# A change to a kernel

A Trainium2 kernel in raw Bass. Each change is traced through the code before it is run; then its result is given, and at the end why.

## The inputs

From the reference program:

~~~python
kernel_name = 'mk_flamingo_gated_d2_seqx_r8_b06e83'
~~~

The reference program's inputs, by name, type and shape:

~~~text
x: float32 [8, 256, 128]
ctx_1024: float32 [8, 512, 128]
g_xattn: float32 [2]
g_ffn: float32 [2]
L0_xattn_Wq: float32 [128, 128]
L0_xattn_bq: float32 [128]
L0_xattn_Wk: float32 [128, 128]
L0_xattn_bk: float32 [128]
L0_xattn_Wv: float32 [128, 128]
L0_xattn_bv: float32 [128]
L0_xattn_Wo: float32 [128, 128]
L0_xattn_bo: float32 [128]
L0_ffn_gate_w: float32 [8, 128]
L0_ffn_gate_b: float32 [8]
L0_ffn_w1: float32 [8, 512, 128]
L0_ffn_b1: float32 [8, 512]
L0_ffn_w2: float32 [8, 128, 512]
L0_ffn_b2: float32 [8, 128]
L1_xattn_sa_wq: float32 [128, 128]
L1_xattn_sa_bq: float32 [128]
L1_xattn_sa_wk: float32 [128, 128]
L1_xattn_sa_bk: float32 [128]
L1_xattn_sa_wv: float32 [128, 128]
L1_xattn_sa_bv: float32 [128]
L1_xattn_ln1_g: float32 [128]
L1_xattn_ln1_b: float32 [128]
L1_xattn_ca_wq: float32 [128, 128]
L1_xattn_ca_bq: float32 [128]
L1_xattn_ca_wk: float32 [128, 128]
L1_xattn_ca_bk: float32 [128]
L1_xattn_ca_wv: float32 [128, 128]
L1_xattn_ca_bv: float32 [128]
L1_xattn_ln2_g: float32 [128]
L1_xattn_ln2_b: float32 [128]
L1_xattn_fc1_w: float32 [128, 512]
L1_xattn_fc1_b: float32 [512]
L1_xattn_fc2_w: float32 [512, 128]
L1_xattn_fc2_b: float32 [128]
L1_xattn_ln3_g: float32 [128]
L1_xattn_ln3_b: float32 [128]
L1_ffn_g1: float32 [128]
L1_ffn_g2: float32 [128]
L1_ffn_wq: float32 [128, 128]
L1_ffn_wk: float32 [128, 32]
L1_ffn_wv: float32 [128, 32]
L1_ffn_wo: float32 [128, 128]
L1_ffn_gate: float32 [128, 4]
L1_ffn_w1: float32 [4, 128, 384]
L1_ffn_w2: float32 [4, 384, 128]
L1_ffn_w3: float32 [4, 128, 384]
~~~

## The kernel

This version passes the check below. Parts that the changes do not touch are left out, as marked.

~~~python
from contextlib import ExitStack
import numpy as np
import concourse.bass as bass
import concourse.mybir as mybir
from concourse.alu_op_type import AluOpType as ALU
F32 = mybir.dt.float32
BF16 = mybir.dt.bfloat16
ACT = mybir.ActivationFunctionType
AX = mybir.AxisListType
P = 128
D = 128
B = 8
SQ = 256
QT = SQ // P
SC = 512
HEADS = 16
HD = D // HEADS
PARTS = 3
ROWS = PARTS * PARTS * HD
MROW = 96
KROWS = MROW + PARTS
GH = 4
NG = HEADS // GH
VW = 32
SCALE = float(HD) ** -0.5
RING = 8
MAX_AT = 1
TWO_ONES = float(np.array(0x3F803F80, np.uint32).view(np.float32))
PARTS_AT, RES_AT, INPUTS_AT = (0, 4), 4, 12
HALVES = 2
HH = HEADS // HALVES
BIG = -1.0e30
E0, H0 = 8, 512
E1, H1 = 4, 384
HF = 512
BLK = 512
NBLK = B * SQ // BLK
BT = BLK // P
EPS = 1e-5
EPS_RMS = 1.1920928955078125e-07
class Lin:
    def __init__(self, k, m=0):
        self.k, self.m = k, m
    def __add__(self, o):
        return Lin(self.k + o.k, self.m + o.m) if isinstance(o, Lin) else Lin(self.k + o, self.m)
    def __sub__(self, o):
        return self + (-o)
    def __mul__(self, c):
        return Lin(self.k * c, self.m * c)
    def half(self):
        return Lin(self.k // 2, self.m // 2)
    def odd(self):
        return self.k % 2
    def on(self, j):
        return self.k if j is None or self.m == 0 else j * self.m + self.k
class Att:
    def __init__(self, n, name, keys, own_kv, rope, wo, tail):
        self.n, self.name, self.keys, self.own_kv, self.rope, self.wo, self.tail = n, name, keys, own_kv, rope, wo, tail
        self.kt = keys // P
        self.slots = HEADS * self.kt * SQ // 1024
        self.hps = HEADS // self.slots
        self.gs = self.slots // NG
        self.lead = 2 * self.gs + 1
ATTS = [
    Att(0, "att0", SC, False, False, True, "gate"),
    Att(1, "att1", SQ, True, False, False, "affine"),
    Att(2, "att2", SC, False, False, False, "affine"),
    Att(3, "att3", SQ, True, True, True, "rms"),
]
SLOT0 = [sum(a.slots for a in ATTS[:n]) * B for n in range(4)]
IN0 = [sum((1 if a.own_kv else 2) for a in ATTS[:n]) * 16 * B // 2 for n in range(4)]
def att_steps(a, misc0, split_post, last_post=()):
    gs, sl = a.gs, a.slots
    segs = []
    count = [misc0]
    def number(steps, iters):
        uses = sum(s[3] for s in steps)
        out = []
        for kind, b, arg, use in steps:
            out.append((kind, b, arg, Lin(count[0], uses if iters else 0) if use else None))
            count[0] += use
        if iters:
            count[0] += uses * (iters - 1)
        segs.append((iters, out))
    def s_units(b, s, out, u):
        out.append(("S", b, (s, u), 0))
        if u == 1 and s % gs == gs - 1:
            out.append(("maxsplit", b, s // gs, 0))
    def project(b):
        return [("q", b, None, 1), ("k", b, None, 1)]
    def output(b):
        it = {6: [("ctx", b, 0, 1)], 7: [("ctx", b, 1, 1)], 15: [("nT", b, None, 1)]}
        if a.wo:
            it[8] = [("aT", b, None, 1)]
            it[11] = [("proj", b, None, 1)]
            it[14] = [("apply", b, None, 0)]
        else:
            it[8] = [("resid", b, None, 0)]
            it[12] = [("apply", b, None, 0)]
        return it
    def body(b, first, left):
        items = {p: [] for p in range(16)}
        def put(p, *steps):
            items[p] += list(steps)
        put(MAX_AT, ("maxT", b, 1, 1))
        if left >= 1:
            for hf in range(HALVES):
                put(PARTS_AT[hf], ("loadqk", b + 1, hf, 0))
        if not first:
            put(RES_AT, ("loadres", b - 1, None, 0))
        put(MAX_AT + 4, ("maxT", b, 2, 1))
        put(MAX_AT + 8, ("maxT", b, 3, 1))
        if left >= 1:
            put(MAX_AT + 12, ("maxT", b + 1, 0, 1))
        if left >= 2:
            put(2, ("q", b + 2, None, 1), ("qsplit", b + 2, None, 0))
            put(4, ("k", b + 2, None, 1), ("ksplit", b + 2, 0, 0))
            put(5, ("qstore", b + 2, None, 0))
            if a.kt > 2:
                put(9, ("ksplit", b + 2, 1, 0))
            put(10 if a.kt == 2 else 14, ("kstore", b + 2, None, 0))
        if not first:
            for p, st in output(b - 1).items():
                put(p, *st)
        if left >= 1:
            put(10, ("v", b + 1, None, 1))
        if left >= 3:
            put(INPUTS_AT, ("loadin", b + 3, None, 0))
        if b.m == 0 and a.n < 2:
            put(7, ("weights", b, None, 0))
        out = []
        for s in range(sl):
            out.append(("E", b, s, 0))
            t = s + a.lead
            lead = (b, t) if t < sl else (b + 1, t - sl)
            has = t < sl or left >= 1
            if has:
                s_units(*lead, out, 0)
            per = 16 // sl
            out += items[per * s]
            if s >= gs or not first:
                out.append(("AV", b if s >= gs else b - 1, ((s // gs - 1) % NG, s % gs), 0))
            if has:
                s_units(*lead, out, 1)
            if per == 2:
                out += items[per * s + 1]
        return out
    pre = [("loadin", Lin(b), None, 0) for b in range(2)]
    for b in range(2):
        pre += project(Lin(b)) + [("qsplit", Lin(b), None, 0), ("ksplit", Lin(b), 0, 0)]
        if a.kt > 2:
            pre.append(("ksplit", Lin(b), 1, 0))
        if last_post:
            old = [("before", st[1], (st[0], st[2]), st[3]) for st in last_post]
            if b == 0:
                at = len(pre) - 5
                pre[at:] = [pre[at], old[0], pre[at + 1], old[1], pre[at + 2], old[2]] + pre[at + 3:]
            else:
                at = len(pre) - 5
                pre[at:at] = old[3:4]
                pre += old[4:]
        if b == 0:
            pre += [("qstore", Lin(b), None, 0), ("kstore", Lin(b), None, 0), ("loadqk", Lin(0), 0, 0), ("loadqk", Lin(0), 1, 0),
                    ("v", Lin(0), None, 1), ("loadin", Lin(2), None, 0)]
    for s in range(a.lead):
        for u in range(2):
            s_units(Lin(0), s, pre, u)
    pre += [("qstore", Lin(1), None, 0), ("kstore", Lin(1), None, 0), ("maxT", Lin(0), 0, 1)]
    number(pre, None)
    number(body(Lin(0), True, 7), None)
    iters = (B - 4) // 2
    number(body(Lin(1, 2), False, 3) + body(Lin(2, 2), False, 3), iters)
    for b in range(2 * iters + 1, B):
        number(body(Lin(b), False, B - 1 - b), None)
    last = Lin(B - 1)
    post = [st for p, sts in sorted(output(last).items()) for st in sts]
    tail = [("loadres", last, None, 0)] + [("AV", last, (NG - 1, p), 0) for p in range(gs)]
    number(tail if split_post else tail + post, None)
    return segs, post, count[0]
def program(nc, dram, outs):
    es = ExitStack()
    with es:
        def sb(name, shape, dt=F32):
            return es.enter_context(nc.sbuf_tensor(name, shape, dt))
        def sem(name):
            return es.enter_context(nc.semaphore(name))
        def scratch(name, shape, dt=F32):
            return nc.dram_tensor(name, shape, dt, kind="Internal").ap()
        T = B * SQ
        feat = {n: scratch(f"feat_{n}", (P, T)) for n in ("att0", "moe0", "att1", "att2", "ffn", "att3", "moe1")}
        rows = {n: scratch(f"rows_{n}", (T, D)) for n in ("x1", "x2", "z", "y1", "y2", "x3", "z4", "u")}
        rows["x"], rows["out"] = dram["x"], outs[0]
        q_scr = scratch("q_parts", (2, PARTS, P, SQ), BF16)
        k_scr = scratch("k_parts", (2, (2 * PARTS - 1) * P * SC), BF16)
        def k_parts(par, keys):
            rows = k_scr[par][0:(2 * PARTS - 1) * P * keys]
            return rows.rearrange("(t p c) -> t p c", t=2 * PARTS - 1, p=P)
        RES = {"att0": ("x", "x1"), "att1": ("z", "y1"), "att2": ("y1", "y2"), "att3": ("z4", "u")}
        NEXT = {"att0": "moe0", "att1": "att2", "att2": "ffn", "att3": "moe1"}
        e_ps = es.enter_context(nc.psum_tensor("e_ps", [P, 2, 1024], F32))
        s_ps = es.enter_context(nc.psum_tensor("s_ps", [P, 2, 512], F32))
        av_ps = es.enter_context(nc.psum_tensor("av_ps", [P, 512], F32))
        misc = es.enter_context(nc.psum_tensor("misc", [P, 512], F32))
        hid_ps = e_ps[:, :, :].rearrange("p a (b c) -> p (a b) c", b=2)
        ident = sb("ident", [P, P])
        identb = sb("identb", [P, P], BF16)
        wts = sb("wts", [P, 16, D])
        WI = {n: i for i, n in enumerate(("att0_q", "att0_k", "att0_v", "att0_o", "att1_q", "att1_k", "att1_v",
                                          "att2_q", "att2_k", "att2_v", "att3_q", "att3_qs", "att3_k", "att3_ks",
                                          "att3_v", "att3_o"))}
        vecs = sb("vecs", [P, 12, D])
        VI = {n: i for i, n in enumerate(("att0_bo", "att0_bv", "att1_bv", "att2_bv", "att1_g", "att1_b",
                                          "att2_g", "att2_b", "ffn_g", "ffn_b", "g1", "att3_g"))}
        cols = sb("cols", [P, 8])
        CI = {n: i for i, n in enumerate(("att0_q", "att0_k", "att1_q", "att1_k", "att2_q", "att2_k", "fc2_b"))}
        qbias = sb("qbias", [P, 8])
        gates = sb("gates", [P, 4])
        tg = sb("tg", [P, 4])
        GI = {"att0": 0, "ffn": 1, "moe0": 2, "moe1": 3}
        ropes = sb("ropes", [P, 4, SQ])
        mask_f = sb("mask_f", [P, 3, P])
        maskb = sb("maskb", [P, 3, P], BF16)
        nhalf = sb("nhalf", [P, BT])
        epss = sb("epss", [P, 2, BT])
        zeros = sb("zeros", [P, QT, GH])
        zero8 = zeros[:, :, :]
        wbig = sb("wbig", [P, 2 * E0 * H0])
        w1_0 = wbig[:, 0:E0 * H0].rearrange("p (e h) -> p e h", e=E0)
        w2_0 = wbig[:, E0 * H0:2 * E0 * H0].rearrange("p (e t d) -> p e t d", e=E0, t=H0 // P)
        w1_1 = wbig[:, 0:E1 * H1].rearrange("p (e h) -> p e h", e=E1)
        w3_1 = wbig[:, E1 * H1:2 * E1 * H1].rearrange("p (e h) -> p e h", e=E1)
        w2_1 = wbig[:, 2 * E1 * H1:3 * E1 * H1].rearrange("p (e t d) -> p e t d", e=E1, t=H1 // P)
        fc1 = wbig[:, 3 * E1 * H1:3 * E1 * H1 + HF]
        fc2 = wbig[:, 3 * E1 * H1 + HF:3 * E1 * H1 + 2 * HF].rearrange("p (t d) -> p t d", t=HF // P)
        b1_0 = sb("b1_0", [P, E0, H0 // P])
        b2_0 = sb("b2_0", [E0, D])
        gw0 = sb("gw0", [P, E0])
        gb0 = sb("gb0", [P, E0])
        iota = sb("iota", [P, E0])
        sel_f = sb("sel_f", [E0, E0, P])
        sel_b = sb("sel_b", [E0, E0, P], BF16)
        fc1b = sb("fc1b", [P, HF // P])
        gw1 = sb("gw1", [P, E1])
        Kst = sb("Kst", [P, 2, HEADS, SC], BF16)
        Kst2 = Kst[:, :, :, :].rearrange("p a h c -> p a (h c)")
        def k_heads(keys):
            return Kst2[:, :, 0:HEADS * keys].rearrange("p a (h c) -> p a h c", h=HEADS)
        Qst = sb("Qst", [P, 2, HEADS, SQ], BF16)
        Vx = sb("Vx", [P, 2, SC // P, HEADS, VW])
        prob = sb("prob", [P, RING, 1024])
        OT = sb("OT", [P, 2, NG, SQ])
        inT = sb("inT", [P, 2, SQ])
        ctxT = sb("ctxT", [P, 2, SC])
        qk = sb("qk", [P, 3 * SC])
        kf, rk = qk[:, 0:SC], qk[:, SC:2 * SC]
        qf, rq = qk[:, 2 * SC:2 * SC + SQ], qk[:, 2 * SC + SQ:3 * SC]
        qp = sb("qp", [P, PARTS, SQ], BF16)
        kp = sb("kp", [P, PARTS, SC], BF16)
        rt = sb("rt", [P, 2, SQ])
        nmax = sb("nmax", [P, 4, QT, GH])
        mres = sb("mres", [P, 2, QT * GH])
        mparts = sb("mparts", [P, 4, QT, PARTS, GH], BF16)
        mrow = sb("mrow", [PARTS * GH, 2, SQ], BF16)
        rden = sb("rden", [P, HEADS])
        att = sb("att", [P, QT, D])
        aT = sb("aT", [P, SQ])
        res = sb("res", [P, 2, QT, D])
        newres = sb("newres", [P, 2, QT, D])
        normed = sb("normed", [P, 2, QT, D])
        nT = sb("nT", [P, SQ])
        stats = sb("stats", [P, BT, 6])
        mv = sb("mv", [P, BT, 2])
        rin = sb("rin", [P, BT])
        rstd = sb("rstd", [P, BT])
        hid = prob[:, 0:4, :].rearrange("p a (b c) -> p (a b) c", b=2)
        gated = prob[:, 4:8, :].rearrange("p a (b c) -> p (a b) c", b=2)
        fin = sb("fin", [P, 2, BLK])
        fres = OT[:, 0, :, :].rearrange("p a b -> p (a b)").rearrange("p (a t d) -> p a t d", a=2, t=BT)
        fres2 = OT[:, 1, :, :].rearrange("p a b -> p (a b)").rearrange("p (a t d) -> p a t d", a=2, t=BT)
        ft1, ft2, ft3 = (qk[:, SC * n:SC * n + SC].rearrange("p (t d) -> p t d", t=BT) for n in range(3))
        ysb, fT = ctxT[:, 0, :], ctxT[:, 1, :]
        lg = sb("lg", [P, BT, E0])
        lg2 = sb("lg2", [P, BT, E0])
        lg3 = sb("lg3", [P, BT, E0])
        lg4 = sb("lg4", [P, BT, E0])
        oh1 = sb("oh1", [P, BT, E0])
        mx = sb("mx", [P, BT])
        mn = sb("mn", [P, BT])
        ohb = sb("ohb", [P, BT, E0], BF16)
        ohT = sb("ohT", [E0, BLK], BF16)
        ohTf = sb("ohTf", [E0, BLK])
        tmp = sb("tmp", [P, 512])
        const_loaded = sem("const_loaded")
        weights_loaded = sem("weights_loaded")
        operands_set = sem("operands_set")
        consts_made = sem("consts_made")
        in_loaded = [sem("in_loaded0"), sem("in_loaded1")]
        q_stored = [sem("q_stored0"), sem("q_stored1")]
        k_stored = [sem("k_stored0"), sem("k_stored1")]
        qk_loaded = [[sem(f"qk_loaded{par}_{hf}") for hf in range(HALVES)] for par in range(2)]
        rows_landed = [sem("rows_landed0"), sem("rows_landed1")]
        res_loaded = [sem("res_loaded0"), sem("res_loaded1")]
        out_stored = [sem("out_stored0"), sem("out_stored1")]
        s_filled = sem("s_filled")
        s_drained = sem("s_drained")
        e_filled = sem("e_filled")
        probs_ready = sem("probs_ready")
        av_filled = sem("av_filled")
        av_drained = sem("av_drained")
        misc_filled = sem("misc_filled")
        misc_drained = sem("misc_drained")
        q_ready = sem("q_ready")
        k_ready = sem("k_ready")
        q_split = sem("q_split")
        k_split = sem("k_split")
        max_split = sem("max_split")
        stats_ready = sem("stats_ready")
        rstd_ready = sem("rstd_ready")
        norm_ready = sem("norm_ready")
        fin_loaded = [sem("fin_loaded0"), sem("fin_loaded1")]
        f_loaded = [sem("f_loaded0"), sem("f_loaded1")]
        f_stats = sem("f_stats")
        f_rstd = sem("f_rstd")
        f_norm = sem("f_norm")
        gate_ready = sem("gate_ready")
        exp_in = sem("exp_in")
        exp_out = sem("exp_out")
        mask_filled = sem("mask_filled")
        hid_filled = sem("hid_filled")
        hid_ready = sem("hid_ready")
        gated_ready = sem("gated_ready")
        gated_used = sem("gated_used")
        y_filled = sem("y_filled")
        y_ready = sem("y_ready")
        plan = []
        misc_at = 0
        stored_at = 0
        fstat_at = fnorm_at = fload_at = fin_at = 0
        hid_at = mask_at = ga_at = gate_at = yb_at = 0
        order = ["norm0", "att0", "moe0", "att1", "att2", "ffn", "att3", "moe1"]
        atts = {a.name: a for a in ATTS}
        for name in order:
            ph = {"name": name, "misc": misc_at, "stored": stored_at}
            if name in atts:
                ph["att"] = atts[name]
                ph["segs"], post, misc_at = att_steps(atts[name], misc_at, True, post if name == "att2" else ())
                stored_at += 2 * 16 * B // 2
            else:
                if name != "norm0":
                    ph["before"], ph["post"] = plan[-1]["att"], post
                ph.update(fstat=fstat_at, fnorm=fnorm_at, fload=fload_at, fin=fin_at, hid=hid_at, mask=mask_at,
                          ga=ga_at, gate=gate_at, y=yb_at)
                misc_at += len(FF_ORDER[name])
                stored_at += 16 * NBLK // 2 * {"norm0": 1, "moe0": 3, "ffn": 3, "moe1": 1}[name]
                fload_at += 8 * NBLK // 2 * {"norm0": 1, "moe0": 2, "ffn": 4, "moe1": 4}[name]
                fin_at += 16 * NBLK // 2 // (1 + (name == "norm0"))
                fstat_at += NBLK * {"norm0": 1, "moe0": 1, "ffn": 3, "moe1": 0}[name]
                fnorm_at += NBLK * {"norm0": 1, "moe0": 1, "ffn": 1, "moe1": 0}[name]
                hid_at += NBLK * {"norm0": 0, "moe0": E0 * 4, "ffn": 4, "moe1": E1 * 3}[name]
                ga_at += NBLK * {"norm0": 0, "moe0": E0 * 4, "ffn": 0, "moe1": E1 * 3}[name]
                mask_at += NBLK * {"norm0": 0, "moe0": E0, "ffn": 0, "moe1": E1}[name]
                gate_at += NBLK * {"norm0": 0, "moe0": 1, "ffn": 0, "moe1": 1}[name]
                yb_at += NBLK * (name != "norm0")
            plan.append(ph)
        FF = {
# ... lines 366 to 372 left out
        CONSTS = 16 * 6
        WEIGHTS = 16 * 10
# ... lines 375 to 377 left out
        FIRST_BLOCK = {a.n: plan[i - 1]["stored"] + 16 * FF[plan[i - 1]["name"]]["stores"] for a in ATTS
                       for i, p in enumerate(plan) if p["name"] == a.name and plan[i - 1]["name"] in FF}
        V_USE = {}
# ... lines 381 to 386 left out
        def v_made(a, b):
            if (a.name, b.k, b.m) in V_USE:
                return V_USE[(a.name, b.k, b.m)] + 1
            base = V_USE[(a.name, 2, 2)]
            return Lin(base.k + (b.k - 2) * (base.m // 2) + 1, base.m if b.m else 0)
        def post_misc(ph, k):
            key = (("post", k), 0)
            return Lin(ph["misc"] + FF_ORDER[ph["name"]].index(key)) if key in FF_ORDER[ph["name"]] else None
        def post_step(step_fn, ph, k):
            kind, b, arg, use = ph["post"][k]
            step_fn(ph["before"], kind, b, arg, post_misc(ph, k), None)
        def tail_misc(ph, i):
            return FF_ORDER[ph["name"]].index(("nT", i))
        block = es.enter_context(nc.Block())
        def batch_no(a, b):
            return b + B * a.n
        def group_no(a, b, g):
            return (b + B * a.n) * NG + g
        def slot_no(a, b, s):
            return b * a.slots + (SLOT0[a.n] + s)
        def in_count(a, b):
            per = 16 if a.own_kv else 32
            return b.half() * per + (IN0[a.n] + per)
        def value(eng, c, j):
            return c.on(j) if j is None or c.m == 0 else eng.snap(c.on(j))
        def run_att(eng, ph, step_fn):
            for iters, steps in ph["segs"]:
                if iters:
                    with eng.Fori(0, iters) as j:
                        for st in steps:
                            step_fn(ph["att"], st[0], st[1], st[2], st[3], j)
                else:
                    for kind, b, arg, use in steps:
                        if kind == "before":
                            step_fn(ATTS[ph["att"].n - 1], arg[0], b, arg[1], use, None)
                        else:
                            step_fn(ph["att"], kind, b, arg, use, None)
        @block.sync
        def _(sp):
            n_const = [0]
            def const(dst, src):
                sp.dma_start(dst, src).then_inc(const_loaded, 16)
                n_const[0] += 1
            def weight(dst, src):
                sp.dma_start(dst, src).then_inc(weights_loaded, 16)
            count_regs = [sp.alloc_register(f"count{i}") for i in range(2)]
            def early(c, j, i):
                if j is None or c.m == 0:
                    return c.k
                sp.reg_mov(count_regs[i], c.on(j))
                return count_regs[i]
            def load_fin(name, i):
                sp.dma_start(fin[:, i % 2, :], feat[name][:, i * BLK:(i + 1) * BLK]).then_inc(fin_loaded[i % 2], 16)
            def load_block(ph, i):
                name, f = ph["name"], FF[ph["name"]]
                par = i % 2
                if i >= 2 and name != "norm0":
                    sp.wait_ge(out_stored[par], ph["stored"] + 16 * f["stores"] * (i // 2))
                blk = slice(i * BLK, (i + 1) * BLK)
                for dst, src in {"norm0": [(fres if i < 2 else fres2, "x")], "moe0": [(fres, "x1")], "ffn": [(fres, "y2"), (fres2, "x2")],
                                 "moe1": [(fres, "u"), (fres2, "x3")]}[name]:
                    landed = fin_loaded if name == "norm0" and i >= 2 else f_loaded
                    sp.dma_start(dst[:, par, :, :], rows[src][blk, :].rearrange("(t p) d -> p t d", p=P)) \
                        .then_inc(landed[par], 16)
# ... lines 451 to 476 left out
            def store_rows(name, blk, par):
                for src, dst in {"norm0": [], "moe0": [(ft1, "x2"), (ft2, "z")], "ffn": [(ft2, "x3"), (ft3, "z4")],
                                 "moe1": [(ft1, "out")]}[name]:
                    sp.dma_start(rows[dst][blk, :].rearrange("(t p) d -> p t d", p=P), src[:, :, :]) \
                        .then_inc(out_stored[par], 16)
            def att_step(a, kind, b, arg, m, j):
# ... lines 483 to 496 left out
                elif kind == "loadin":
# ... lines 498 to 514 left out
                    if not a.own_kv:
                        sp.dma_start(ctxT[:, par, :], dram["ctxT"][at]).then_inc(in_loaded[par], 16)
                elif kind == "qstore":
                    before = early(n.half() * 96, j, 0)
                    sp.wait_ge(q_split, (n + 1).on(j))
                    if n.m or n.k >= 2:
                        for hf in range(HALVES):
                            sp.wait_ge(qk_loaded[par][hf], before)
                    sp.dma_start(q_scr[par].rearrange("t p c -> p t c"), qp[:, :, :]).then_inc(q_stored[par], 16)
                elif kind == "kstore":
                    sp.wait_ge(k_split, (n + 1).on(j))
                    dst = k_parts(par, a.keys).rearrange("t p c -> p t c")
                    sp.dma_start(dst[:, 0:3, :], kp[:, :, 0:a.keys]).then_inc(k_stored[par], 16)
                    sp.dma_start(dst[:, 3:5, :], kp[:, 0:2, 0:a.keys]).then_inc(k_stored[par], 16)
                elif kind == "loadqk":
                    stored_q = early((n.half() + 1) * 16, j, 0)
                    stored_k = early((n.half() + 1) * 32, j, 1)
                    done = (arg + 1) * a.slots // HALVES
                    if a.name == "att2" and b.m == 0 and b.k < 2:
                        sp.wait_ge(e_filled, SLOT0[a.n])
# ... lines 535 to 610 left out
            def ones_rows():
                po.drain()
                po.memset(Kst[MROW:P, :, :, :].bitcast(F32), TWO_ONES).then_inc(operands_set, 1)
            def split(src, parts, r, c0, c1, sem_in, count, j):
                po.drain()
                po.wait_ge(sem_in, count)
                po.tensor_tensor(r[:, c0:c1], src[:, c0:c1], parts[:, 0, c0:c1], ALU.subtract)
                po.drain()
                po.tensor_copy(parts[:, 1, c0:c1], r[:, c0:c1])
                po.drain()
                return po.tensor_tensor(parts[:, 2, c0:c1], r[:, c0:c1], parts[:, 1, c0:c1], ALU.subtract)
# ... lines 622 to 650 left out
            def rsqrt(t, how):
                if how == 2:
                    po.tensor_tensor(rin[:, 0:t], mv[:, 0:t, 0], mv[:, 0:t, 0], ALU.mult)
                    po.drain()
                    po.tensor_tensor(rin[:, 0:t], rin[:, 0:t], mv[:, 0:t, 1], ALU.add)
                    po.drain()
                    po.tensor_tensor(rin[:, 0:t], rin[:, 0:t], epss[:, 1, 0:t], ALU.add)
                else:
                    po.tensor_tensor(rin[:, 0:t], mv[:, 0:t, 1], epss[:, 0, 0:t], ALU.add)
                po.drain()
                return po.tensor_tensor(rstd[:, 0:t], rin[:, 0:t], nhalf[:, 0:t], ALU.pow)
# ... lines 662 to 790 left out
            def stats_of(src, t):
                ve.drain()
                for i in range(t):
                    ve.bn_stats(stats[:, i, :], src[:, i, :])
                ve.drain()
                for i in range(t):
                    last = ve.bn_aggr(mv[:, i, :], stats[:, i, :])
                return last
            def apply_norm(dst, src, t, rms=False):
                for i in range(t):
                    if rms:
                        last = ve.tensor_scalar(dst[:, i, :], src[:, i, :], rstd[:, i:i + 1], None, ALU.mult)
                    else:
                        last = ve.tensor_scalar(dst[:, i, :], src[:, i, :], mv[:, i, 0:1], rstd[:, i:i + 1],
                                                ALU.subtract, ALU.mult)
                return last
            def over(v, t):
                return vecs[:, VI[v], :].unsqueeze(1).to_broadcast([P, t, D])
# ... lines 809 to 1059 left out
        def _(pe):
            pe.wait_ge(consts_made, 1)
            def take_misc(m, j):
                if m.m or m.k > 0:
                    pe.wait_ge(misc_drained, m.on(j))
            def att_step(a, kind, b, arg, m, j):
# ... lines 1066 to 1070 left out
                if kind == "S":
                    s, u = arg
                    c = slot_no(a, b, s) * 2 + u
                    if u == 0 and s % (a.slots // HALVES) == 0:
                        pe.wait_ge(qk_loaded[par][s // (a.slots // HALVES)], ((n.half() + 1) * 96).on(j))
                    Ks = k_heads(a.keys)
                    if c.m or c.k >= 2:
# ... lines 1078 to 1178 left out
            def ff_block(ph):
                name, f = ph["name"], FF[ph["name"]]
                ybase = {"moe0": 0, "ffn": 1, "moe1": 2}.get(name, 0)
                for kind, i in FF_STEPS[name]:
# ... lines 1183 to 1186 left out
                    if (kind, i) in FF_ORDER[name]:
                        take_misc(Lin(ph["misc"] + FF_ORDER[name].index((kind, i))), None)
                    x = fin[:, par, :]
                    if kind == "nT":
# ... lines 1191 to 1286 left out
    def tail(i):
        if name == "moe1":
            return [("back", i)]
        if name == "moe0":
            return [("back", i), ("tail2", i), ("nT", i)]
        return [("back", i), ("tail2", i), ("tail3", i), ("tail4", i), ("nT", i)]
    def gate(i):
        return [("gate", i), ("choose", i), ("spread", i)] if name != "ffn" else []
# ... lines 1295 to 1325 left out
POST_AT = {"moe0": (2, 5), "ffn": (4, 6), "moe1": (2, 5)}
FF_STEPS = {"norm0": ff_steps("norm0", 0, 0, 0), "moe0": ff_steps("moe0", E0, 4, 4), "ffn": ff_steps("ffn", 1, 4, 4),
            "moe1": ff_steps("moe1", E1, 3, 3)}
POST_USES = {"moe0": (0, 1, 2, 3, 5), "ffn": (0, 1, 4), "moe1": (0, 1, 2, 3, 5)}
FF_ORDER = {n: [s for s in st if s[0] in ("nT", "gate", "spread", "back")
                or (s[0][0] == "post" and s[0][1] in POST_USES[n])] for n, st in FF_STEPS.items()}
def kernel(**inputs):
# ... lines 1333 to 1385 left out
    dram = {n: nc.dram_tensor(f"in_{n}", v.shape, mybir.dt.from_np(v.dtype), kind="ExternalInput").ap()
            for n, v in host.items()}
    out = nc.dram_tensor("out", (B * SQ, D), F32, kind="ExternalOutput").ap()
# ... lines 1389 to 1392 left out
~~~

## The check

Each version is built for the chip and then run in the instruction-level simulator with its race detector on. The run must end, and the outputs must be finite and agree with the reference within bounds. A version can fail by a data race, a semaphore race, a deadlock, NaN or inf, wrong values, a read of memory that it has not written, or a refusal by the build. The simulator fills memory that was never written with NaN and refuses most reads of bytes that still belong to an earlier tile.

## Change 1, to the kernel above

~~~diff
--- before.py
+++ after.py
@@ -26,8 +26,8 @@
 RING = 8
 MAX_AT = 1
 TWO_ONES = float(np.array(0x3F803F80, np.uint32).view(np.float32))
-PARTS_AT, RES_AT, INPUTS_AT = (0, 4), 4, 12
-HALVES = 2
+PARTS_AT, RES_AT, INPUTS_AT = (0, 3, 7, 11), 4, 12
+HALVES = 4
 HH = HEADS // HALVES
 BIG = -1.0e30
 E0, H0 = 8, 512
@@ -160,7 +160,7 @@
                 pre[at:at] = old[3:4]
                 pre += old[4:]
         if b == 0:
-            pre += [("qstore", Lin(b), None, 0), ("kstore", Lin(b), None, 0), ("loadqk", Lin(0), 0, 0), ("loadqk", Lin(0), 1, 0),
+            pre += [("qstore", Lin(b), None, 0), ("kstore", Lin(b), None, 0), *[("loadqk", Lin(0), hf, 0) for hf in range(HALVES)],
                     ("v", Lin(0), None, 1), ("loadin", Lin(2), None, 0)]
     for s in range(a.lead):
         for u in range(2):
~~~

### Trace

1. The hunks in order.
 - Hunk 1: `PARTS_AT` goes from (0, 4) to (0, 3, 7, 11) and `HALVES` from 2 to 4, so `HH` = 16 // 4 = 4 heads. It touches `qk_loaded` (2 × 4 semaphores, not 2 × 2), the loads into `Qst` and `Kst`, the load gate `done`, the store wait loop and the `S` wait.
 - Hunk 2: the prologue's two literal `loadqk` steps become one per `hf` in 0..3.

2. Does every new semaphore exist, and is each part issued once per batch? `qk_loaded = [[sem(...) for hf in range(HALVES)] for par in range(2)]` makes eight uniquely named ones. The printed list stays around sixty, under the 256 the Trainium skill gives per core. `for hf in range(HALVES): put(PARTS_AT[hf], ...)` indexes four entries. Batch 0 comes from the prologue and batch b+1 from body b while `left >= 1`, so batches 1..7 are covered, without repeats.

3. Do divisions stay whole? With 512 keys, `kt` = 4, `slots` = 16, `hps` = 1, `gs` = 4, `lead` = 9. With 256 keys, `slots` = 8, `hps` = 2, `gs` = 2, `lead` = 5. `a.slots // HALVES` is 4 or 2 slots, four heads in each case, equal to `HH`. `done` is 4, 8, 12, 16 or 2, 4, 6, 8. The parts tile 16 heads exactly.

4. Does the count 96 still hold? The wait is `pe.wait_ge(qk_loaded[par][s // (a.slots // HALVES)], ((n.half() + 1) * 96).on(j))`. It is per part, not divided by a part count; the earlier version used 96 for eight heads. The five stored key planes and three query planes fit three windows plus three copies, six DMAs of 16. The `loadqk` DMA lines themselves are left out, so their use of `HH` cannot be read.

5. Does each part arrive before PE needs it without a cycle? In a 16-slot body b, `S` of batch b+1 part 0 begins at s = 7, part 1 at s = 11, part 2 at s = 15, part 3 at s = 3 of body b+1. Loads stand at 0, 3, 7, 11. For 8 slots, `per` = 2: needs are at s = 3, 5, 7 and next body's s = 1, positions 6, 10, 14 and 2; loads again at 0, 3, 7, 11. Each load precedes its need in program order.

6. Can SP stall in front of a later part? Before part 3 stand, among others, `loadres` at 4, `qstore` at 5, possibly max-row work at 1, 5 and 9, and for 8 slots `kstore` at 10, after part 3's predecessors. `maxT(b, 3)` needs scores 12..15 of batch b, produced at s = 3..6, from part 3 loaded in body b-1. PE reaching s = 9 needs only part 0 of b+1, loaded at 0. The projections and splits for b+2 sit at 2, 4, 9, earlier than part 1's first need at 11. For 8 slots, `kstore` at 10 needs a split at 4, while part 2 was issued at 7. No printed cycle appears.

7. Can a moved load overwrite operands still in use? Batch b+1 uses the parity of b-1. All `E` steps of b-1 precede body b on PE, and `done` supplies a per-part gate on `e_filled`; the gate line itself is among those left out. Positions 7 and 11 are later than 4, which gives the old readers more time. For att1 to att2, where the layout changes from 256 to 512 keys, `sp.wait_ge(e_filled, SLOT0[a.n])` covers all earlier slots whatever the part.

8. Are the scratch stores safe against parts now read late? `qstore` for b+2 writes the parity of b. Its loop `for hf in range(HALVES): sp.wait_ge(qk_loaded[par][hf], before)` asks all four parts; `before` counts the loads of b, issued by position 11 of body b-1. `kstore` follows on SP behind those waits. Parts of b+1 issued at 7 and 11 read the other parity, next stored in body b+1 behind its own `qstore` wait.

9. Can a part's semaphore be met by a later batch's increments? Its next load, batch b+3, is for heads whose `E` of b+1 must come after the matching `S` wait. Same-part loads are therefore not in flight together, which matters since the Trainium skill warns that shared DMA counts can be met early.

10. Hunk 2: does the longer prologue shift an index? For att2, `at = len(pre) - 5` is taken before the four loads at b = 0; at b = 1 the last five entries are still that batch's two projections and three splits. `loadqk` uses no misc count, so `number` is unaffected. The nine or five leading slots need parts 0..2, all issued.

11. Weighing: no fault is found. The riskiest access is the late part-3 load, against scratch reuse; the four-way `qstore` wait closes it. The residual doubt is the unseen `loadqk` body. A pass is expected.

Verdict before the run: it passes the check (chance of passing: 86 in 100).

### Result

The version passed the check. It also gave the right result on a Trainium2 chip.

## Why change 1 passed

A near version deadlocked:

~~~text
DeadlockException: Deadlock detected!
simulate(): machine quiescent with 23 timeline(s) still parked — deadlock:
  core 0 I-11032: parked on SemWait { wait: SyncWait { sync_type: semaphore, id: 112, ant_name: Some("qk_loaded0_2"), wait_mode: sem_ge_imm, wait_value: Some(96), wait_reg: None }, receive_overhead_ns: 12 }
  core 0 I-120: parked on SemWait { wait: SyncWait { sync_type: semaphore, id: 131, ant_name: Some("misc_drained"), wait_mode: sem_ge_imm, wait_value: Some(10), wait_reg: None }, receive_overhead_ns: 0 }
[cut]
~~~

From that version to this one:

~~~diff
--- before.py
+++ after.py
@@ -161,5 +161,5 @@
                 pre += old[4:]
         if b == 0:
-            pre += [("qstore", Lin(b), None, 0), ("kstore", Lin(b), None, 0), ("loadqk", Lin(0), 0, 0), ("loadqk", Lin(0), 1, 0),
+            pre += [("qstore", Lin(b), None, 0), ("kstore", Lin(b), None, 0), *[("loadqk", Lin(0), hf, 0) for hf in range(HALVES)],
                     ("v", Lin(0), None, 1), ("loadin", Lin(2), None, 0)]
     for s in range(a.lead):
~~~

With `HALVES = 4`, PE waits on `qk_loaded[par][s // (a.slots // HALVES)]` for 96 in four parts. The bodies load only batch `b + 1`, so the parts of batch 0 must all come from the prologue.

The line that keeps this right is `*[("loadqk", Lin(0), hf, 0) for hf in range(HALVES)]`. att0 has 16 slots, four per part, and `a.lead` is 9. The prologue's `S` steps run slots 0 to 8, and slot 8 waits on part 2. Slots 12 to 15, part 3, come in body 0 from s = 3.

The near version differs only in this line, which still listed parts 0 and 1. Its message shows I-11032 parked on `qk_loaded0_2` for 96; the printed code puts that wait at slot 8 on PE. The printed steps issue no load of that part for batch 0, so 96 cannot arrive. The wait on `misc_drained` for 10 (I-120) is likely a consequence.

The rule comes from the code and the message: a waited part needs its own load. In the bodies, loads at 0, 3, 7 and 11 precede the needs at s = 7, 11, 15 and the next body's s = 3; for 8 slots the needs fall at positions 6, 10, 14 and 2. The passing run and the chip run agree.

The trace in hindsight. Step 10 decided it, with "The nine or five leading slots need parts 0..2, all issued"; step 2 had counted batch 0's parts as coming from the prologue. Recounted, nine slots in fours and five slots in twos both reach part 2.

Step 4's make-up of the six DMAs was a guess, since the `loadqk` DMA lines are left out. Steps 7 and 9 leaned on the `done` gate, whose wait is also left out. The passing run settles for the checker that these loads reach the waited counts and that no race was detected. The last step ranked the late part-3 load as riskiest, while the near version broke at the prologue's part 2.

To carry over. When a load is split into more parts with a semaphore each, list every place that issues the parts, the prologue included, and check that each part waited on for the first batch has a load there.
